# A change to a kernel

A Trainium2 kernel in raw Bass. Each change is traced through the code before it is run; then its result is given, and at the end why.

## The kernel

This version passes the check below. Parts that the changes do not touch are left out, as marked.

~~~python
from contextlib import ExitStack
import concourse.bass as bass
from concourse import mybir
F32 = mybir.dt.float32
F16 = mybir.dt.float16
BF16 = mybir.dt.bfloat16
I32 = mybir.dt.int32
U32 = mybir.dt.uint32
U8 = mybir.dt.uint8
ALU = mybir.AluOpType
ACT = mybir.ActivationFunctionType
AX = mybir.AxisListType
EPS_LN = 1e-5
EPS_SIGMA = 1e-8
MAGIC = 12582912.0
Q4 = (-8.0, 7.0)
Q8 = (-128.0, 127.0)
MASKED = -1e-32
class Uses:
    def __init__(self, order):
        self.bank, self.nth, self.per_batch = {}, {}, {}
        for name, bank in order:
            self.bank[name] = bank
            self.nth[name] = self.per_batch.get(bank, 0)
            self.per_batch[bank] = self.nth[name] + 1
    def before(self, name, n):
        return n * self.per_batch[self.bank[name]] + self.nth[name]
    def upto(self, name, n):
        return n * self.per_batch[self.bank[name]] + self.nth[name] + 1
def decoder_layer(nc, A, out, scr):
    BATCH, SEQ, DIM = A["x"].shape
    CTX = A["ctx"].shape[1]
    O3 = A["qkv_w"].shape[0]
    CH = O3 // 3
    HEADS = A["q_alpha"].shape[1]
    HD = CH // HEADS
    PT = SEQ // 2
    TILES = BATCH * 2
    C4 = DIM // 128
    OC = O3 // 128
    XD = A["Wq"].shape[1]
    XREP = DIM // XD
    KC = 6
    KT = CTX // KC
    EXPERTS, _, FF = A["W1"].shape
    SCALE = float(HD) ** -0.5
    INV_SQRT_DIM = float(DIM) ** -0.5
    assert PT == 112 and KT == 125 and DIM == 512 and HD == 16 and XD == 32 and EXPERTS == 8
    SLOT = 128
    PICKS = 2 * BATCH * SEQ
    FFN_TILES = PICKS // SLOT + EXPERTS
    FEWEST_TILES = PICKS // SLOT + 1
    SLICE = 240
    CAP = BATCH * SLICE
    CAP_TILES = CAP // SLOT
    assert SLICE > SEQ and CAP % SLOT == 0
    FC = FF // 128
    PIECE = C4 * 128 + DIM
    RING = 4
    NSTAGE = 2
    EACH = 2
    ATT = 16
    STEPS = ATT + 8
    SRING, PRING = 2, 3
    CTXT_AT = {0: 0, 1: 1, 4: 2, 8: 3, 10: 4, 11: 5}
    KV_AT = {12: 0, 14: 1}
    KVN_AT, COV_AT = 16, 18
    LN_AT = 13
    XT_AT = {15: 0, 16: 1}
    QKV_AT = {17: 0, 19: 1, 20: 2}
    CLIP_AT, VN_AT = 21, 22
    SPLIT_AT = {9: 0, 20: 1}
    EARLY = EACH * (BATCH - 2)
    order = []
    for q in range(STEPS):
        if q < ATT:
            order.append((("s", q), q % SRING))
        if 3 <= q < ATT + 3:
            order.append((("pt", q - 3), 2 + (q - 3) % 2))
        if q in (4, 12):
            order.append((("o", q // 8), 4))
        if q in (13, 21):
            order.append((("oT", q // 8 - 1), 3))
        if q in (14, 22):
            order.append((("pj", q // 8 - 1), 2))
    order += [(u, 5) for u in (("x2T", 0), ("x2T", 1), "q2", "y", "var", "qn", ("st", 0), ("st", 1), ("st", 2), "av",
                               "hT", ("wo", 0), ("wo", 1), ("x4T", 0), ("x4T", 1), "lg")]
    order += [(("ctxT", k), 6) for k in range(KC)] + [(u, 6) for u in (("kv", 0), ("kv", 1), "kvN", "C")]
    order += [(u, 7) for u in (("xT", 0), ("xT", 1), ("qkv", 0), ("qkv", 1), ("qkv", 2), "vN")]
    U = Uses(order)
    with ExitStack() as ctx:
        def sb(name, shape, dt):
            return ctx.enter_context(nc.sbuf_tensor(name, shape, dt))
        def sem(name):
            return ctx.enter_context(nc.semaphore(name))
        B = [ctx.enter_context(nc.psum_tensor(f"bank{i}", [128, 512], F32)) for i in range(8)]
# ... lines 97 to 128 left out
        boutb = sb("boutb", [PT, DIM], F32)
        gammab = sb("gammab", [PT, DIM], F32)
        betab = sb("betab", [PT, DIM], F32)
        brb = sb("brb", [PT, EXPERTS], F32)
        iota8 = sb("iota8", [PT, EXPERTS], F32)
# ... lines 134 to 145 left out
        w_exp = sb("w_exp", [128, 2, 2, FC, PIECE], F16)
# ... lines 147 to 150 left out
        WORK_WORDS = 9290
        class Region:
            def __init__(self, whole):
                self.whole, self.at = whole, 0
            def take(self, parts, n, dt=F32):
                words = n if dt in (F32, I32, U32) else (n + 1) // 2
                t = self.whole[0:parts, self.at:self.at + words]
                self.at += words
                assert self.at <= self.whole.shape[1], self.at
                return t if dt == F32 else t.bitcast(dt)
        lent = Region(w_exp[:, 1].rearrange("p a f n -> p (a f n)").bitcast(F32))
# ... lines 162 to 168 left out
        raw_at, q_at = lent.at, KC * DIM
# ... lines 170 to 172 left out
        x2n = lent.take(PT, 2 * DIM).rearrange("p (j c) -> p j c", j=2)
# ... lines 174 to 176 left out
        work = sb("work", [128, WORK_WORDS], F32)
        own = Region(work[:, :])
# ... lines 179 to 187 left out
        def tokens_last(region):
            return region.take(128, 2 * SEQ, F16).rearrange("p (o t) -> p o t", o=2)
        def tokens_first(region):
            return region.take(PT, 2 * CH, F16).rearrange("p (j c) -> p j c", j=2)
# ... lines 192 to 212 left out
        mv = own.take(PT, 16).rearrange("p (l j s) -> p l j s", l=4, j=2)
        ve = own.take(PT, 8).rearrange("p (l j) -> p l j", l=4)
        rstd = own.take(PT, 8).rearrange("p (l j) -> p l j", l=4)
# ... lines 216 to 228 left out
        idxf = own.take(PT, 4).rearrange("p (j e) -> p j e", j=2)
        prep = Region(lent.whole[:, raw_at:])
        qkv_raw = prep.take(128, OC * DIM).rearrange("p (t c) -> p t c", t=OC)
        wout_raw = prep.take(128, XREP * XD // 128 * DIM).rearrange("p (t c) -> p t c", t=DIM // 128)
        proj_raw = prep.take(128, DIM // 128 * CH).rearrange("p (t c) -> p t c", t=DIM // 128)
        prep2 = Region(lent.whole[:, q_at:q_at + C4 * CTX])
        qkv_int = prep2.take(128, OC * DIM, F16).rearrange("p (t c) -> p t c", t=OC)
        proj_int = prep2.take(128, DIM // 128 * CH).rearrange("p (t c) -> p t c", t=DIM // 128)
        ffn = Region(work[:, :])
        xg = ffn.take(128, 2 * DIM, F16)
        xgT = ffn.take(128, 8 * 128, F16).rearrange("p (c t) -> p c t", c=8)
        h32 = ffn.take(128, 2 * 512).rearrange("p (r n) -> p r n", r=2)
        hTh = ffn.take(128, FC * 128, F16).rearrange("p (f t) -> p f t", f=FC)
        hTl = ffn.take(128, FC * 128, F16).rearrange("p (f t) -> p f t", f=FC)
        ysb = ffn.take(128, DIM)
        more_stage = [ffn.take(128, PIECE) for _ in range(RING - NSTAGE)]
        allp = ffn.take(PT, TILES * 2 * EXPERTS).rearrange("p (t k e) -> p t k e", t=TILES, k=2)
        posy = ffn.take(PT, TILES * 2).rearrange("p (t k) -> p t k", t=TILES)
        total = ffn.take(PT, EXPERTS)
        tot_i = ffn.take(PT, EXPERTS, I32)
        tl = ffn.take(PT, EXPERTS)
        ends = [ffn.take(PT, EXPERTS) for _ in range(2)]
        base = ffn.take(PT, EXPERTS)
        shift = ffn.take(PT, EXPERTS)
        zsel = ffn.take(EXPERTS, EXPERTS)
        zsum = ffn.take(EXPERTS, 1)
        NTAB = FFN_TILES + 2
        tile_no = ffn.take(1, NTAB * EXPERTS).rearrange("p (t e) -> p t e", e=EXPERTS)
        past = ffn.take(1, NTAB * EXPERTS).rearrange("p (t e) -> p t e", e=EXPERTS)
        skip = ffn.take(1, EXPERTS)
        tile_f = ffn.take(1, NTAB)
        NOUT = 4
        fin = Region(work[:, :])
        y0 = fin.take(PT, NOUT * DIM).rearrange("p (r c) -> p r c", r=NOUT)
        y1 = fin.take(PT, NOUT * DIM).rearrange("p (r c) -> p r c", r=NOUT)
        rs = fin.take(PT, NOUT * DIM).rearrange("p (r c) -> p r c", r=NOUT)
        oo = fin.take(PT, NOUT * DIM).rearrange("p (r c) -> p r c", r=NOUT)
        crow = fin.take(2 * EXPERTS, DIM)
        coefT = stage[0:2 * EXPERTS].rearrange("p s n -> p (s n)")[:, 0:TILES * PT].rearrange("p (t n) -> p t n", t=TILES)
        coef = sb("coef", [PT, TILES, 2 * EXPERTS], F32)
        ssum = sb("ssum", [PT, TILES], F32)
        pos = sb("pos", [PT, TILES, 2], U32)
        posf = sb("posf", [PT, TILES, 2], F32)
        taken = sb("taken", [PT, EXPERTS], F32)
        first_place = sb("first_place", [PT, EXPERTS], F32)
        xg_tile = sb("xg_tile", [1, FFN_TILES + 2], I32)
        zero_at = sb("zero_at", [EXPERTS, 1], U32)
        tile_tab = sb("tile_tab", [1, EXPERTS + 1], I32)
        b1raw = sb("b1raw", [128, 128], F32)
        b1T = sb("b1T", [128, EXPERTS * FC], F32)
        print("left", nc.sbuf_bytes_remaining, own.at, ffn.at, fin.at, lent.at, raw_at, q_at, prep.at)
        loaded = sem("loaded")
        consts = sem("consts")
        prep_v = sem("prep_v")
        prep_p = sem("prep_p")
        ctx_loaded = sem("ctx_loaded")
        x_loaded = sem("x_loaded")
        stats = [sem(f"stats{k}") for k in range(4)]
        eps_added = [sem(f"eps_added{k}") for k in range(4)]
        rstd_ready = [sem(f"rstd_ready{k}") for k in range(4)]
        normed = [sem(f"normed{k}") for k in range(4)]
        xpb_ready = sem("xpb_ready")
        xh_ready = sem("xh_ready")
        kvc_ready = sem("kvc_ready")
        qkv_ready = sem("qkv_ready")
        vz_ready = sem("vz_ready")
        nb_ready = sem("nb_ready")
        exp_done = sem("exp_done")
        ra_ready = sem("ra_ready")
# ... lines 298 to 333 left out
        hs_ready = sem("hs_ready")
        y_placed = sem("y_placed")
        y_filled = sem("y_filled")
        y_drained = sem("y_drained")
        y_stored = sem("y_stored")
        crow_loaded = sem("crow_loaded")
        numbered = sem("numbered")
        b2_loaded = sem("b2_loaded")
        coef_filled = sem("coef_filled")
        coefT_ready = sem("coefT_ready")
        res_loaded = [sem(f"res_loaded{r}") for r in range(NOUT)]
        y_gathered = [sem(f"y_gathered{r}") for r in range(NOUT)]
        c_filled = sem("c_filled")
        c_drained = sem("c_drained")
        route = sem("route")
        out_stored = [sem(f"out_stored{r}") for r in range(NOUT)]
        vc = sem("vc")
        vx = sem("vx")
        VA_STEPS, VB_STEPS, VC_STEPS, VX_STEPS, VP_STEPS = 3, 2 * ATT, 12, 1, 3
        PREP_V = 5
        CONSTS = 26
        block = ctx.enter_context(nc.Block())
        x_rows = A["x"].rearrange("b (j p) c -> p b j c", p=PT)
        ctx_rows = A["ctx"].rearrange("b (k p) c -> p b k c", p=KT)
        res_rows = scr["res"].rearrange("(b j p) c -> p b j c", p=PT, j=2)
        res_all = scr["res"].rearrange("(t p) c -> p t c", p=PT)
        out_all = out.rearrange("(t p) c -> p t c", p=PT)
        xg_slices = scr["xg"].rearrange("(e b h p) c -> p e (b h) c", e=EXPERTS, b=BATCH, h=2)
        xg_all = scr["xg"].rearrange("(t p) c -> p t c", p=SLOT)
        y_all = scr["y"].rearrange("(t p) c -> p t c", p=SLOT)
        w1_all = A["W1"].rearrange("e (c p) (f m) -> p e f c m", p=128, m=128)
        w2_all = A["W2"].rearrange("e (f p) m -> p e f m", p=128)
        places = [stage[:, k, :] for k in range(NSTAGE)] + more_stage
        def load_piece(sp, e, f, k):
            sp.dma_start(places[k][:, 0:C4 * 128].rearrange("p (e f c m) -> p e f c m", e=1, f=1, c=C4),
                         w1_all[:, bass.ds(e, 1), bass.ds(f, 1)]).then_inc(piece_loaded[k], 16)
            sp.dma_start(places[k][:, C4 * 128:PIECE].unsqueeze(1).unsqueeze(1),
                         w2_all[:, bass.ds(e, 1), bass.ds(f, 1)]).then_inc(piece_loaded[k], 16)
        def row(name):
            v = A[name]
            return v.rearrange("c u -> u c") if len(v.shape) == 2 else v.rearrange("(u c) -> u c", u=1)
        def col(name):
            return A[name].rearrange("(c u) -> c u", u=1)
        def over(v, parts):
            return v.to_broadcast([parts, v.shape[1]])
        def wait_apart(eng, *waits):
            waits = [(s, eng.to_reg(value)) for s, value in waits]
            eng.wait_ge(loaded, LOADED)
            for s, value in waits:
                eng.wait_ge(s, value)
        by_head = "a h b c -> (a b c) h"
        loads = [
# ... lines 386 to 393 left out
            (boutb[:, :], over(row("bout"), PT)),
            (gammab[:, :], over(row("gamma"), PT)),
            (betab[:, :], over(row("beta"), PT)),
            (brb[:, :], over(row("br"), PT)),
            (wkv[:, :, 0:XD], A["Wk"].rearrange("(c p) d -> p c d", p=128)),
# ... lines 399 to 404 left out
            (wr[:, :, :], A["Wr"].rearrange("(c p) e -> p c e", p=128)),
        ]
        for i, name in enumerate(("q_alpha", "q_zp", "k_alpha", "k_zp", "v_alpha", "v_zp", "bias_q", "bias_k")):
            loads.append((headp[:, i:i + 1], A[name].rearrange("a h b c -> h (a b c)")))
        for i, name in enumerate(("attn_alpha", "attn_zp", "v_alpha", "q_alpha", "k_alpha")):
            loads.append((rowp[:, i, :], over(A[name].rearrange(by_head), PT)))
        LOADED = 16 * len(loads)
        def splits(n):
            return not isinstance(n, int) or n < BATCH - 2
        def first_tile(eng, e):
            return eng.value_load(tile_tab[0:1, bass.ds(e, 1)], min_val=0, max_val=FFN_TILES)
        def pipeline(eng, early, late, context, cross, place, project):
            def batch(n, b, cross_too=True, place_too=True, last=False):
                for q in range(STEPS + 1):
                    if q < STEPS:
                        early(q, n, b)
                    if q > 0:
                        context(q - 1, n, b)
                        if cross_too:
                            cross(q - 1, n - 1, 1 - b)
                        if place_too:
                            place(q - 1, n - 2, b)
                        if not last:
                            project(q - 1, n + 1, 1 - b)
                    if q < STEPS:
                        late(q, n, b)
            for q in range(STEPS):
                project(q, 0, 0)
            batch(0, 0, cross_too=False, place_too=False)
            batch(1, 1, place_too=False)
            with eng.Fori(1, BATCH // 2 - 1) as m:
                batch(2 * m, 0)
                batch(2 * m + 1, 1)
            batch(BATCH - 2, 0)
            batch(BATCH - 1, 1, last=True)
            for q in range(STEPS):
                place(q, BATCH - 2, 0)
                cross(q, BATCH - 1, 1)
            for q in range(STEPS):
                place(q, BATCH - 1, 1)
        @block.sync
        def _(sp):
            for k, (dst, src) in enumerate(loads):
                with nc.allow_non_contiguous_dma(reason="small parameter vectors"):
                    sp.dma_start(dst, src).then_inc(loaded, 16)
            def load_x(n):
                sp.dma_start(x_in.unsqueeze(1), x_rows[:, bass.ds(n, 1)]).then_inc(x_loaded, 16)
            def load_ctx(n):
                sp.dma_start(ctx_in.unsqueeze(1), ctx_rows[:, bass.ds(n, 1)]).then_inc(ctx_loaded, 16)
            def load_residual(n):
                sp.dma_start(xpb.unsqueeze(1), x_rows[:, bass.ds(n, 1)]).then_inc(xr_loaded, 16)
            def store_batch(n, b):
                sp.wait_ge(res_ready, n + 1)
                sp.dma_start(res_rows[:, bass.ds(n, 1)], x1s[b].unsqueeze(1)).then_inc(res_stored, 16)
            def load_early(i):
                for k in range(EACH):
                    sp.wait_ge(split_done, i)
                    load_piece(sp, 0, i + k, k)
            def fill_zeros(n, b):
                if not (isinstance(n, int) and n == 0):
                    sp.wait_ge(scattered, 64 * (n - 1))
                for h in range(2):
                    sp.dma_start(xg_slices[:, :, bass.ds(2 * n + h, 1), :].rearrange("p e u c -> p (e u) c"),
                                 zeros16[0:SLICE // 2, :].unsqueeze(1).to_broadcast([SLICE // 2, EXPERTS, 2 * DIM])).then_inc(zero_filled[b], 16)
            def batch(n, b, more_x=True, more=True, before=True):
                if before and more:
                    load_early(EACH * (n - 1))
                if more:
                    last = ("ctxT", KC - 1)
                    sp.wait_ge(filled[U.bank[last]], U.upto(last, n))
                    load_ctx(n + 1)
                if more_x:
                    sp.wait_ge(normed[0], n + 2)
                    load_x(n + 2)
                if before:
                    store_batch(n - 1, 1 - b)
                fill_zeros(n, b)
                if more:
                    sp.wait_ge(x1_ready, 2 * (n + 1))
                    load_residual(n + 1)
# ... lines 485 to 488 left out
            sp.dma_start(y_all[:, FEWEST_TILES:], zeros16[:, :].bitcast(F32).unsqueeze(1).to_broadcast(
                [SLOT, FFN_TILES - FEWEST_TILES, DIM])).then_inc(y_zeroed, 16)
            sp.wait_ge(normed[0], 1)
            load_x(1)
            batch(0, 0, before=False)
# ... lines 494 to 501 left out
            for f in range(EARLY, FC):
                sp.wait_ge(split_done, EARLY)
                if f % RING >= NSTAGE:
                    sp.wait_ge(scattered, 64 * BATCH)
                load_piece(sp, 0, f, f % RING)
            sp.wait_ge(res_stored, 16 * BATCH)
            with sp.Fori(1, EXPERTS) as e:
                with sp.Fori(0, FC // RING) as i:
                    for k in range(RING):
                        sp.wait_ge(split_done, e * FC + i * RING + k - (RING - 1))
                        load_piece(sp, e, i * RING + k, k)
            sp.wait_ge(routed, 1)
# ... lines 514 to 525 left out
        def _(pool):
# ... lines 527 to 563 left out
            def rstd_of(k, n):
                wait_apart(pool, (stats[k], n + 1))
                g.tensor_scalar(ve[:, k], mv[:, k, :, 1], EPS_LN, None, ALU.add).then_inc(eps_added[k], 1)
                pool.wait_ge(eps_added[k], n + 1)
                g.tensor_tensor(rstd[:, k], ve[:, k], powm[0:PT, :], ALU.pow).then_inc(rstd_ready[k], 1)
            def split_piece(w, e, f):
                k = f % RING
                before = EARLY // NSTAGE if k < NSTAGE else 0
                i = before + e * (FC // RING) + f // RING - EARLY // RING
                wait_apart(pool, (piece_loaded[k], 32 * i + 32))
                g.tensor_scalar(w[:, 0, f, :], places[k], 1.0, 0.0, ALU.mult, ALU.add).then_inc(high_done, 1)
                wait_apart(pool, (high_done, e * FC + f + 1))
                g.tensor_tensor(w[:, 1, f, :], places[k], w[:, 0, f, :], ALU.subtract).then_inc(split_done, 1)
            def project(q, n, b):
                if q == LN_AT:
                    rstd_of(0, n)
            def context(q, n, b):
                pass
            def early(q, n, b):
                if q == 1:
                    pool.wait_ge(xr_loaded, 16 * (n + 1))
                    for j in range(2):
                        last = g.tensor_tensor(xpb[:, j], xpb[:, j], projb[:, :], ALU.add)
                    last.then_inc(xpb_ready, 1)
                if q in (15, 23):
                    if q == 15:
                        pool.wait_ge(xpb_ready, n + 1)
                    u = ("pj", q // 8 - 1)
                    pool.wait_ge(drained[U.bank[u]], U.upto(u, n))
                    j = q // 8 - 1
                    g.tensor_tensor(x1s[b][:, j], x1s[b][:, j], xpb[:, j], ALU.add).then_inc(x1_ready, 1)
            def late(q, n, b):
                q -= 1
                if 0 <= q < ATT:
                    if q >= PRING:
                        u = ("pt", q - PRING)
                        pool.wait_ge(filled[U.bank[u]], U.upto(u, n))
                    wait_apart(pool, (ra_ready, n * ATT + q + 1))
                    for h in range(2):
                        H = 2 * (q % 8) + h
                        last = g.tensor_scalar(Pb[0:PT, q % PRING, h], Eb[0:PT, q % PRING, h],
                                               ra[:, q, h:h + 1], zH[:, H:H + 1], ALU.mult, ALU.add)
                    last.then_inc(affine_done, 1)
            def cross(q, n, b):
                if q == 0:
                    rstd_of(1, n)
                if q == 1:
                    pool.wait_ge(x1_ready, 2 * (n + 1))
                    for j in range(2):
                        last = g.tensor_tensor(x2[:, j], x1s[b][:, j], boutb[:, :], ALU.add)
                    last.then_inc(x1b_ready, 1)
                if q == 6:
                    pool.wait_ge(drained[U.bank["var"]], U.upto("var", n))
                    g.tensor_tensor(sg, vr, powh[0:PT, :], ALU.pow).then_inc(sg_ready, 1)
                if q == 16:
                    rstd_of(2, n)
                if q == 17:
                    rstd_of(3, n)
                if q in SPLIT_AT and splits(n):
                    k = SPLIT_AT[q]
                    f = bass.ds(EACH * n + k, 1)
                    wait_apart(pool, (high_done, EACH * n + k + 1))
                    g.tensor_tensor(w_exp[:, 0, 1, f, :], stage[:, k:k + 1, :], w_exp[:, 0, 0, f, :],
                                    ALU.subtract).then_inc(split_done, 1)
            def place(q, n, b):
                if q == 5:
                    wait_apart(pool, (placed, n + 1), (zero_filled[b], 16 * (n - b) + 32), (xs_ready, n + 1))
                    for j in range(2):
                        for k in range(2):
                            g.indirect_dma_start(scr["xg"], bass.IndirectOffsetOnAxis(ap=place_now[:, j, k:k + 1], axis=0),
                                                 xs[:, j], None).then_inc(scattered, 16)
            pipeline(pool, early, late, context, cross, place, project)
            for i in range(EARLY, FC):
                split_piece(w_exp[:, 0], 0, i)
            pool.wait_ge(placed, BATCH)
            g.iota(tile_no, pattern=[[1, FFN_TILES + 2], [0, EXPERTS]], base=0, channel_multiplier=0,
                   allow_small_or_imprecise_dtypes=True).then_inc(numbered, 1)
            def split_expert(e, place, first):
                if not first:
                    wait_apart(pool, (y_filled, first_tile(pool, e - 1)))
                for f in range(FC):
                    split_piece(w_exp[:, place], e, f)
            split_expert(1, 1, True)
            pool.wait_ge(routed, 1)
            with pool.Fori(1, EXPERTS // 2) as m:
                for place in range(2):
                    split_expert(2 * m + place, place, False)
            pool.wait_ge(y_zeroed, 16)
            pool.wait_ge(y_placed, 1)
            wait_apart(pool, (y_stored, 16 * first_tile(pool, EXPERTS)))
            g.indirect_dma_start(crow[0:EXPERTS, :], None, scr["y"],
                                 bass.IndirectOffsetOnAxis(ap=zero_at[:, :], axis=0)).then_inc(crow_loaded, 16)
            for i in range(TILES):
                r = i % NOUT
                if i >= NOUT:
                    pool.wait_ge(c_drained, i - NOUT + 1)
# ... lines 660 to 663 left out
        def _(act):
# ... lines 665 to 667 left out
            def open_(u, n):
                act.wait_ge(filled[U.bank[u]], U.upto(u, n))
                return B[U.bank[u]]
            def copy_out(u, n, dst, src):
                act.wait_ge(filled[U.bank[u]], U.upto(u, n))
                s.activation(dst, src, ACT.Copy).then_inc(drained[U.bank[u]], 1)
# ... lines 674 to 688 left out
            def context(q, n, b):
                if q in CTXT_AT and CTXT_AT[q] % 2 == 0:
                    k = CTXT_AT[q]
                    copy_out(("ctxT", k), n, ctxT[:, :, k * KT:(k + 1) * KT],
                             B[6][:, 0:4 * KT].rearrange("p (c t) -> p c t", c=C4))
                if q in KV_AT:
                    h = KV_AT[q]
                    bank = open_(("kv", h), n)
                    s.activation(kvT[:, h * CTX // 2:(h + 1) * CTX // 2], bank[0:2 * XD, 0:CTX // 2], ACT.Identity,
                                 bias=bkv[:, 0:1], accum_out=ksum[:, h:h + 1]).then_inc(drained[6], 1)
                if q == KVN_AT:
                    copy_out("kvN", n, kvN[:, :, 0:2 * XD], B[6][0:KT, 0:KC * 2 * XD].rearrange("p (k d) -> p k d", k=KC))
            def early(q, n, b):
                if 4 <= q < ATT + 4 and q % 2 == 0:
                    u = ("pt", q - 4)
                    if q - 4 >= PRING:
                        act.wait_ge(av_done, n * ATT + q - 4 - PRING + 1)
                    bank = open_(u, n)
                    s.activation(ptb[:, (q - 4) % PRING].rearrange("p k h t -> p (k h t)"), bank[0:PT, 0:4 * PT],
                                 ACT.Identity, bias=nmagic[0:PT, 0:1]).then_inc(drained[U.bank[u]], 1)
                if q in (14, 22):
                    copy_out(("oT", q // 8 - 1), n, oT, B[3][:, 0:2 * PT].rearrange("p (c t) -> p c t", c=2))
            def late(q, n, b):
                if q < ATT:
                    u = ("s", q)
                    act.wait_ge(nb_ready, n * ATT + q + 1)
                    if q >= PRING:
                        act.wait_ge(affine_done, n * ATT + q - PRING + 1)
                    bank = open_(u, n)
                    for h in range(2):
                        H = 2 * (q % 8) + h
# ... lines 720 to 722 left out
                    last.then_inc(drained[U.bank[u]], 1)
            def cross(q, n, b):
                if q in SPLIT_AT and splits(n):
                    k = SPLIT_AT[q]
                    act.wait_ge(piece_loaded[k], 32 * (n + 1))
                    s.activation(w_exp[:, 0, 0, bass.ds(EACH * n + k, 1), :], stage[:, k:k + 1, :], ACT.Copy)\
                        .then_inc(high_done, 1)
                if q == 2:
                    copy_out(("x2T", 0), n, x2T[:, :, 0:PT], B[5][:, 0:4 * PT].rearrange("p (c t) -> p c t", c=C4))
                if q == 4:
                    bank = open_("q2", n)
                    s.activation(q2, bank[0:XD, 0:SEQ], ACT.Identity, bias=bq2[:, 0:1]).then_inc(drained[5], 1)
                if q == 8:
                    copy_out("qn", n, qn, B[5][0:XD, 0:SEQ])
                if 9 <= q < 12:
                    a = q - 9
                    bank = open_(("st", a), n)
                    for k in (2 * a, 2 * a + 1):
                        last = s.activation(E2[0:KT, k], bank[0:KT, k % 2 * SEQ:(k % 2 + 1) * SEQ], ACT.Exp,
                                            bias=mbias[:, bass.ds(n * KC + k, 1)])
                    last.then_inc(drained[5], 1)
                if q == 13:
                    copy_out("hT", n, hdT, B[5][0:XD, 0:SEQ])
                if q == 19:
                    copy_out(("x4T", 0), n, x2T[:, :, 0:PT], B[5][:, 0:4 * PT].rearrange("p (c t) -> p c t", c=C4))
                    act.wait_ge(scattered, 64 * n)
                    for j in range(2):
                        last = s.activation(xs[:, j, 0:DIM], x2n[:, j], ACT.Copy)
                    last.then_inc(xsh_ready, 1)
                if q == 23:
                    act.wait_ge(mlg_ready, n + 1)
                    for j in range(2):
                        last = s.activation(pe8[:, j], lg[:, j], ACT.Exp, bias=mlg[:, j:j + 1],
                                            accum_out=psum8[:, j:j + 1])
                    last.then_inc(pe_ready, 1)
            def place(q, n, b):
                pass
# ... lines 760 to 764 left out
            def load_xg(i):
                at = act.value_load(xg_tile[0:1, bass.ds(i, 1)], min_val=0, max_val=EXPERTS * CAP_TILES - 1)
                act.dma_start(xg.unsqueeze(1), xg_all[:, bass.ds(at, 1)]).then_inc(xg_loaded, 16)
            load_xg(0)
            act.wait_ge(xT_filled, 1)
# ... lines 770 to 790 left out
        def _(pe):
            t = nc.tensor
            def close(mm, u):
                mm.then_inc(filled[U.bank[u]], 1)
            def open_(u, n):
                pe.wait_ge(drained[U.bank[u]], U.before(u, n))
                return B[U.bank[u]]
# ... lines 798 to 819 left out
            def project(q, n, b):
                if q in XT_AT:
                    j = XT_AT[q]
                    if j == 0:
                        pe.wait_ge(normed[0], n + 1)
                    bank = open_(("xT", j), n)
                    for c in range(C4):
# ... lines 827 to 845 left out
            def context(q, n, b):
                if q in CTXT_AT:
                    k = CTXT_AT[q]
                    if k == 0:
                        pe.wait_ge(ctx_loaded, 16 * (n + 1))
                    bank = open_(("ctxT", k), n)
                    for c in range(C4):
                        last = t.transpose(bank[:, c * KT:(c + 1) * KT], ctx_in[:, k, c * 128:(c + 1) * 128],
                                           ident[0:KT, 0:KT])
                    close(last, ("ctxT", k))
                if q in KV_AT:
                    h = KV_AT[q]
                    bank = open_(("kv", h), n)
                    for c in range(C4):
                        last = t.matmul(bank[0:2 * XD, 0:CTX // 2], wkv[:, c, :],
                                        ctxT[:, c, h * CTX // 2:(h + 1) * CTX // 2], start=(c == 0), stop=(c == C4 - 1))
                    close(last, ("kv", h))
                if q == KVN_AT:
                    wait_apart(pe, (drained[6], U.before("kvN", n)), (kvc_ready, n + 1))
                    for k in range(KC):
                        last = t.transpose(B[6][0:KT, k * 2 * XD:(k + 1) * 2 * XD], kvT[:, k * KT:(k + 1) * KT],
                                           ident[0:2 * XD, 0:2 * XD])
                    close(last, "kvN")
                if q == COV_AT:
                    bank = open_("C", n)
                    for k in range(KC):
                        last = t.matmul(bank[0:XD, 0:XD], kvN[:, k, 0:XD], kvN[:, k, 0:XD], start=(k == 0), stop=(k == KC - 1))
                    close(last, "C")
            def early(q, n, b):
                pass
            def late(q, n, b):
# ... lines 877 to 886 left out
                if 3 <= q < ATT + 3:
                    bank = open_(("pt", q - 3), n)
                    pe.wait_ge(p_ready, n * ATT + q - 3 + 1)
                    for k in range(2):
                        for h in range(2):
# ... lines 892 to 894 left out
                if 4 <= q < ATT + 4:
# ... lines 896 to 904 left out
                    for h in range(2):
                        H = 2 * (r % 8) + h
# ... lines 907 to 924 left out
                if q in (14, 22):
# ... lines 926 to 930 left out
                    close(last, ("pj", j))
            def cross(q, n, b):
                if q in (2, 3):
                    j = q - 2
                    if j == 0:
                        pe.wait_ge(normed[1], n + 1)
                    bank = open_(("x2T", j), n)
                    for c in range(C4):
# ... lines 939 to 999 left out
            def place(q, n, b):
                if q == 1:
                    pe.wait_ge(batch_marked, n + 1)
                    if isinstance(n, int) and n >= BATCH - 2:
                        pe.wait_ge(drained[4], 2 * BATCH)
                    else:
                        pe.wait_ge(drained[4], U.before(("o", 0), n + 2))
                    for j in range(2):
                        for i in range(j + 1):
                            t.matmul(B[4][0:PT, 8 * j:8 * j + 8], (tri16 if i == j else ones16)[0:PT, 0:PT], marks[:, i],
                                     start=(i == 0), stop=(i == j))
                    for i in range(2):
                        last = t.matmul(B[4][0:PT, 16:24], ones16[0:PT, 0:PT], marks[:, i], start=(i == 0), stop=(i == 1))
                    last.then_inc(place_filled, 1)
            pipeline(pe, early, late, context, cross, place, project)
            def transpose_xg(i):
                pe.wait_ge(xg_loaded, 16 * (i + 1))
                pe.wait_ge(xT_ready, i)
                for c in range(8):
                    last = t.transpose(B[4][:, :].bitcast(F16)[:, c * 128:(c + 1) * 128], xg[:, c * 128:(c + 1) * 128], ident16[:, :])
                last.then_inc(xT_filled, 1)
# ... lines 1021 to 1025 left out
            with pe.Fori(0, EXPERTS // 2) as m:
                for place in range(2):
                    e, w = 2 * m + place, w_exp[:, place]
                    wait_apart(pe, (split_done, e * FC + FC))
                    with pe.Fori(first_tile(pe, e), first_tile(pe, e + 1)) as i:
                        pe.wait_ge(xT_ready, i + 1)
# ... lines 1032 to 1061 left out
        def _(dve):
            v = nc.vector
            class Chain:
                def __init__(self, s, n, per_batch):
                    self.s, self.base, self.k = s, n * per_batch, 0
                def __call__(self, ins, plain=False):
                    self.k += 1
                    ins.then_inc(self.s, 1)
                    if plain:
                        wait_apart(dve, (self.s, self.base + self.k))
                    else:
                        dve.wait_ge(self.s, self.base + self.k)
            prep = sem("prep_chain")
            chained = [0]
            def link(ins):
                chained[0] += 1
                ins.then_inc(prep, 1)
                dve.wait_ge(prep, chained[0])
            dve.wait_ge(loaded, LOADED)
            dve.wait_ge(consts, CONSTS)
# ... lines 1082 to 1126 left out
            def stats_of(k, n, link, src):
                for j in range(2):
                    last = v.bn_stats(st6[:, k, j], src[:, j])
                link(last, plain=True)
                for j in range(2):
                    last = v.bn_aggr(mv[:, k, j], st6[:, k, j])
                last.then_inc(stats[k], 1)
            def norm(k, n, dst, src):
                dve.wait_ge(rstd_ready[k], n + 1)
                for j in range(2):
                    last = v.tensor_scalar(dst[:, j], src[:, j], mv[:, k, j, 0:1], rstd[:, k, j:j + 1],
                                           ALU.subtract, ALU.mult)
                last.then_inc(normed[k], 1)
            def open_(u, n):
                dve.wait_ge(filled[U.bank[u]], U.upto(u, n))
                return B[U.bank[u]]
            chains = {}
            def project(q, n, b):
# ... lines 1145 to 1151 left out
                if q in XT_AT:
# ... lines 1153 to 1155 left out
                    v.tensor_tensor(xl[:, :, t], B[7][:, 0:4 * PT].rearrange("p (c t) -> p c t", c=C4), xh[:, :, t],
                                    ALU.subtract).then_inc(drained[7], 1)
                if q == CLIP_AT:
                    dve.wait_ge(drained[7], U.upto(("qkv", 2), n))
# ... lines 1160 to 1175 left out
            def context(q, n, b):
                if q in CTXT_AT and CTXT_AT[q] % 2 == 1:
                    k = CTXT_AT[q]
                    bank = open_(("ctxT", k), n)
                    v.tensor_copy(ctxT[:, :, k * KT:(k + 1) * KT],
                                  bank[:, 0:4 * KT].rearrange("p (c t) -> p c t", c=C4)).then_inc(drained[6], 1)
                if q == KVN_AT - 1:
                    dve.wait_ge(drained[6], U.upto(("kv", 1), n))
                    Chain(vx, n, VX_STEPS)(v.scalar_tensor_tensor(kshift, ksum[:, 0:1], ksum[:, 1:2], kneg[:, :], ALU.add, ALU.mult))
                    v.tensor_scalar(kvT, kvT, kshift[:, 0:1], None, ALU.add).then_inc(kvc_ready, 1)
                if q == COV_AT:
                    v.tensor_copy(covC, open_("C", n)[0:XD, 0:XD]).then_inc(drained[6], 1)
            def early(q, n, b):
                if q == 0:
                    chains["vb"] = Chain(vb, n, VB_STEPS)
                if 4 <= q < ATT + 4 and q % 2 == 1:
                    u = ("pt", q - 4)
                    if q - 4 >= PRING:
                        dve.wait_ge(av_done, n * ATT + q - 4 - PRING + 1)
                    bank = open_(u, n)
                    v.tensor_scalar(ptb[:, (q - 4) % PRING].rearrange("p k h t -> p (k h t)"), bank[0:PT, 0:4 * PT],
                                    -MAGIC, None, ALU.add).then_inc(drained[U.bank[u]], 1)
                if 2 <= q < ATT + 2:
                    dve.wait_ge(affine_done, n * ATT + q - 2 + 1)
                    P = Pb[0:PT, (q - 2) % PRING]
                    v.tensor_scalar(P, P, MAGIC + Q8[0], MAGIC + Q8[1], ALU.max, ALU.min).then_inc(p_ready, 1)
                if q in (12, 20):
                    bank = open_(("o", q // 8 - 1), n)
                    v.tensor_tensor(o32.rearrange("p (h d) -> p h d", d=HD),
                                    bank[0:PT, 0:CH].rearrange("p (h d) -> p h d", d=HD),
                                    oscale[:, :].unsqueeze(2).to_broadcast([PT, HEADS, HD]),
                                    ALU.mult).then_inc(drained[4], 1)
                if q in (15, 23):
                    j = q // 8 - 1
                    bank = open_(("pj", j), n)
                    if not (isinstance(n, int) and n == 0):
                        dve.wait_ge(res_stored, 16 * (n - 1))
                    v.tensor_tensor(x1s[b][:, j], bank[0:PT, :], palpha[:, :], ALU.mult).then_inc(drained[2], 1)
            def late(q, n, b):
                link = chains["vb"]
                if 1 <= q < ATT + 1:
                    H = slice(2 * ((q - 1) % 8), 2 * ((q - 1) % 8) + 2)
# ... lines 1218 to 1221 left out
                if q < ATT:
                    bank = open_(("s", q), n)
                    H = slice(2 * (q % 8), 2 * (q % 8) + 2)
                    link(v.tensor_reduce(mx[:, q], bank[0:PT, 0:2 * SEQ].rearrange("p (h t) -> p h t", h=2), AX.X, ALU.max))
                    v.tensor_tensor(nb[:, q], mx[:, q], ncH[:, H], ALU.mult).then_inc(nb_ready, 1)
                if q == STEPS - 1:
                    assert link.k == VB_STEPS, link.k
            def cross(q, n, b):
                if q == 0:
                    chains["vc"] = Chain(vc, n, VC_STEPS)
                    dve.wait_ge(x1_ready, 2 * (n + 1))
                    stats_of(1, n, chains["vc"], x1s[b])
                link = chains["vc"]
                if q == 1:
                    norm(1, n, x2n, x1s[b])
                if q == 3:
                    v.tensor_copy(x2T[:, :, PT:SEQ], open_(("x2T", 1), n)[:, 0:4 * PT].rearrange("p (c t) -> p c t", c=C4))\
# ... lines 1239 to 1259 left out
                    last.then_inc(drained[5], 1)
                if q in (14, 15):
                    j = q - 14
                    if j == 0:
                        dve.wait_ge(x1b_ready, n + 1)
                    bank = open_(("wo", j), n)
                    v.tensor_tensor(x2[:, j], bank[0:PT, :], x2[:, j], ALU.add).then_inc(drained[5], 1)
                if q == 16:
                    dve.wait_ge(drained[5], U.upto(("wo", 1), n))
                    stats_of(2, n, link, x2)
                if q == 17:
                    norm(2, n, x2n, x2)
                    dve.wait_ge(normed[2], n + 1)
                    stats_of(3, n, link, x2n)
                    for j in range(2):
                        last = v.tensor_tensor(x1s[b][:, j], x2[:, j], x2n[:, j], ALU.add)
                    last.then_inc(res_ready, 1)
                if q == 18:
                    norm(3, n, x2n, x2n)
                    dve.wait_ge(normed[3], n + 1)
                    for j in range(2):
                        last = v.tensor_tensor(x2n[:, j], x2n[:, j], gammab[:, :], ALU.mult)
                    link(last)
                    for j in range(2):
                        last = v.tensor_tensor(x2n[:, j], x2n[:, j], betab[:, :], ALU.add)
                    last.then_inc(xn4_ready, 1)
                if q == 20:
                    v.tensor_copy(x2T[:, :, PT:SEQ], open_(("x4T", 1), n)[:, 0:4 * PT].rearrange("p (c t) -> p c t", c=C4))\
                        .then_inc(drained[5], 1)
                    dve.wait_ge(xsh_ready, n + 1)
                    for j in range(2):
                        last = v.tensor_tensor(xs[:, j, DIM:2 * DIM], x2n[:, j], xs[:, j, 0:DIM], ALU.subtract)
                    last.then_inc(xs_ready, 1)
                if q == 22:
                    v.tensor_tensor(lg, open_("lg", n)[0:PT, 0:2 * EXPERTS].rearrange("p (j e) -> p j e", j=2),
                                    brb[:, :].unsqueeze(1).to_broadcast([PT, 2, EXPERTS]), ALU.add).then_inc(drained[5], 1)
                    dve.wait_ge(drained[5], U.upto("lg", n))
                    v.tensor_reduce(mlg, lg, AX.X, ALU.max, negate=True).then_inc(mlg_ready, 1)
                if q == 23:
                    dve.wait_ge(pe_ready, n + 1)
                    link(v.reciprocal(pr8, psum8))
                    for j in range(2):
                        last = v.tensor_scalar(prob[:, j], pe8[:, j], pr8[:, j:j + 1], None, ALU.mult)
# ... lines 1303 to 1315 left out
                    last.then_inc(picked, 1)
                    assert link.k == VC_STEPS, link.k
            def place(q, n, b):
                if q == 0:
                    chains["vp"] = Chain(vp, n, VP_STEPS)
                    two = pick[:, bass.ds(2 * n, 2)]
                    dve.wait_ge(picked, n + 1)
                    v.tensor_tensor(marks, two[:, :, 0, :], two[:, :, 1, :], ALU.add).then_inc(batch_marked, 1)
                link = chains["vp"]
                if q == 2:
                    wait_apart(dve, (place_filled, n + 1))
                    link(v.tensor_tensor(slot, B[4][0:PT, 0:16].rearrange("p (j e) -> p j e", j=2),
                                         taken[:, :].unsqueeze(1).to_broadcast([PT, 2, EXPERTS]), ALU.add))
                    v.tensor_tensor(taken[:, :], taken[:, :], B[4][0:PT, 16:24], ALU.add).then_inc(place_drained, 1)
                if q == 3:
                    two = pick[:, bass.ds(2 * n, 2)]
                    for k in range(2):
                        last = v.tensor_tensor(prod[:, :, k], two[:, :, k, :], slot, ALU.mult)
                    link(last)
                    link(v.tensor_reduce(posf[:, bass.ds(2 * n, 2), :], prod, AX.X, ALU.add))
                    wait_apart(dve, (scattered, 64 * n))
                    v.tensor_copy(place_now, posf[:, bass.ds(2 * n, 2), :]).then_inc(placed, 1)
                    assert link.k == VP_STEPS, link.k
            pipeline(dve, early, late, context, cross, place, project)
            routing = [0]
            def link(ins, plain=False):
                routing[0] += 1
                ins.then_inc(route, 1)
                if plain:
                    wait_apart(dve, (route, routing[0]))
                else:
                    dve.wait_ge(route, routing[0])
# ... lines 1348 to 1388 left out
            def drain_xT(i):
                dve.wait_ge(xT_filled, i + 1)
                v.tensor_copy(xgT, B[4][:, :].bitcast(F16).rearrange("p (c t) -> p c t", c=8)).then_inc(xT_ready, 1)
            dve.wait_ge(routed, 1)
            drain_xT(0)
            with dve.Fori(0, first_tile(dve, EXPERTS)) as i:
                for g in range(4):
# ... lines 1396 to 1400 left out
                    dve.wait_ge(hh_ready, 4 * i + g + 1)
                    v.tensor_tensor(hTl[:, fs], h, hTh[:, fs], ALU.subtract).then_inc(hs_ready, 1)
                drain_xT(i + 1)
                dve.wait_ge(y_filled, i + 1)
# ... lines 1405 to 1416 left out
_INS = {
# ... lines 1418 to 1428 left out
def kernel(**inputs):
# ... lines 1430 to 1435 left out
    for short, name in _INS.items():
        a = _np.ascontiguousarray(inputs[name])
        arrays[f"in_{short}_dram"] = a
        args[short] = nc.dram_tensor(f"in_{short}_dram", a.shape, _mybir.dt.from_np(a.dtype), kind="ExternalInput").ap()
# ... lines 1440 to 1447 left out
    scr = {k: nc.dram_tensor(f"scr_{k}", shape, dt, kind="Internal").ap() for k, (shape, dt) in scratch.items()}
    out = nc.dram_tensor("out_0_dram", (tokens, dim), _mybir.dt.float32, kind="ExternalOutput").ap()
# ... lines 1450 to 1453 left out
~~~

## The check

Each version is built for the chip and then run in the instruction-level simulator with its race detector on. The run must end, and the outputs must be finite and agree with the reference within bounds. A version can fail by a data race, a semaphore race, a deadlock, NaN or inf, wrong values, a read of memory that it has not written, or a refusal by the build. The simulator fills memory that was never written with NaN and refuses most reads of bytes that still belong to an earlier tile. The race detector takes semaphore waits and drains, with what follows from them, as order. Queue order serves between TensorE's matmuls and transposes, except in the row-tile case below; on another engine it does not order a compute instruction's write after an earlier compute instruction's read, whatever the distance. It also counts as data races, when nothing orders them, two engines on one PSUM bank and 32-partition quadrant, reads included; two matmuls from different row tiles of one tiling mode into one bank and quadrant; and two Pool instructions in which different Q7 cores both read or both write the same 16 partitions, the cores being counted from each operand's start partition. A wait on an engine's compute instruction covers its earlier compute instructions. Most reads of SBUF or PSUM bytes last written under another tensor's name are refused, padding included.

## Change 1, to the kernel above

~~~diff
--- before.py
+++ after.py
@@ -69,6 +69,8 @@
     XT_AT = {15: 0, 16: 1}
     QKV_AT = {17: 0, 19: 1, 20: 2}
     CLIP_AT, VN_AT = 21, 22
+    CROSS_STEPS = 24
+    CROSS_AT = list(range(24))
     SPLIT_AT = {9: 0, 20: 1}
     EARLY = EACH * (BATCH - 2)
     order = []
@@ -349,7 +351,7 @@
         out_stored = [sem(f"out_stored{r}") for r in range(NOUT)]
         vc = sem("vc")
         vx = sem("vx")
-        VA_STEPS, VB_STEPS, VC_STEPS, VX_STEPS, VP_STEPS = 3, 2 * ATT, 12, 1, 3
+        VA_STEPS, VB_STEPS, VC_STEPS, VX_STEPS, VP_STEPS = 3, 2 * ATT, 11, 1, 3
         PREP_V = 5
         CONSTS = 26
         block = ctx.enter_context(nc.Block())
@@ -420,8 +422,9 @@
                         early(q, n, b)
                     if q > 0:
                         context(q - 1, n, b)
-                        if cross_too:
-                            cross(q - 1, n - 1, 1 - b)
+                        for c in range(CROSS_STEPS):
+                            if cross_too and CROSS_AT[c] == q - 1:
+                                cross(c, n - 1, 1 - b)
                         if place_too:
                             place(q - 1, n - 2, b)
                         if not last:
@@ -437,7 +440,7 @@
                 batch(2 * m + 1, 1)
             batch(BATCH - 2, 0)
             batch(BATCH - 1, 1, last=True)
-            for q in range(STEPS):
+            for q in range(CROSS_STEPS):
                 place(q, BATCH - 2, 0)
                 cross(q, BATCH - 1, 1)
             for q in range(STEPS):
@@ -633,11 +636,11 @@
                             g.indirect_dma_start(scr["xg"], bass.IndirectOffsetOnAxis(ap=place_now[:, j, k:k + 1], axis=0),
                                                  xs[:, j], None).then_inc(scattered, 16)
             pipeline(pool, early, late, context, cross, place, project)
-            for i in range(EARLY, FC):
-                split_piece(w_exp[:, 0], 0, i)
             pool.wait_ge(placed, BATCH)
             g.iota(tile_no, pattern=[[1, FFN_TILES + 2], [0, EXPERTS]], base=0, channel_multiplier=0,
                    allow_small_or_imprecise_dtypes=True).then_inc(numbered, 1)
+            for i in range(EARLY, FC):
+                split_piece(w_exp[:, 0], 0, i)
             def split_expert(e, place, first):
                 if not first:
                     wait_apart(pool, (y_filled, first_tile(pool, e - 1)))
@@ -1275,13 +1278,14 @@
                         last = v.tensor_tensor(x1s[b][:, j], x2[:, j], x2n[:, j], ALU.add)
                     last.then_inc(res_ready, 1)
                 if q == 18:
-                    norm(3, n, x2n, x2n)
-                    dve.wait_ge(normed[3], n + 1)
-                    for j in range(2):
-                        last = v.tensor_tensor(x2n[:, j], x2n[:, j], gammab[:, :], ALU.mult)
-                    link(last)
-                    for j in range(2):
-                        last = v.tensor_tensor(x2n[:, j], x2n[:, j], betab[:, :], ALU.add)
+                    for j in range(2):
+                        last = v.scalar_tensor_tensor(x2n[:, j], x2n[:, j], mv[:, 3, j, 0:1], gammab[:, :],
+                                                      ALU.subtract, ALU.mult)
+                    last.then_inc(normed[3], 1)
+                    wait_apart(dve, (normed[3], n + 1), (rstd_ready[3], n + 1))
+                    for j in range(2):
+                        last = v.scalar_tensor_tensor(x2n[:, j], x2n[:, j], rstd[:, 3, j:j + 1], betab[:, :],
+                                                      ALU.mult, ALU.add)
                     last.then_inc(xn4_ready, 1)
                 if q == 20:
                     v.tensor_copy(x2T[:, :, PT:SEQ], open_(("x4T", 1), n)[:, 0:4 * PT].rearrange("p (c t) -> p c t", c=C4))\
~~~

### Trace

1. Hunks in order.
 - `CROSS_STEPS = 24` and `CROSS_AT = list(range(24))`: plain Python tables.
 - `VC_STEPS` 12 to 11: base of the `vc` chain.
 - `pipeline`: `cross` is called through `CROSS_AT`.
 - Tail loop: `range(STEPS)` becomes `range(CROSS_STEPS)`.
 - Pool: the `iota` into `tile_no` and its `placed` wait move ahead of the `split_piece` loop for f from EARLY to FC-1. Touches `work`, `numbered`, `high_done`, `split_done`.
 - DVE `cross(18)`: `norm(3)`, a multiply by `gammab` and an add of `betab` become two pairs of `scalar_tensor_tensor`. Touches `x2n`, `mv[:, 3]`, `rstd[:, 3]`, `normed[3]`, `rstd_ready[3]`, `xn4_ready`.

2. Pipeline. ATT = 16, so STEPS = 24. For q = 1 the inner loop finds only c = 0, since `CROSS_AT[0] == 0`; for q = 13 it finds c = 12; for q = 24 it finds c = 23. Each is called once, in the old place between `context` and `place`. The tail runs q = 0..23 for both `place` and `cross`, as before. The emitted stream is unchanged.

3. The `vc` chain. The old q = 18 held one `link(last)`, which is gone; the new code calls no `link`. The count falls by one, from 12 to 11, and the base becomes n * 11. The end of q = 23 asserts `link.k == VC_STEPS`. Some links lie in left-out lines of `cross`, but the diff does not touch them, so 11 agrees. For n = 0 the waits run 1..11 and for n = 1 they run 12..22.

4. Arithmetic at q = 18. Old: ((x - mean) * rstd) * gamma + beta. New: (x - mean) * gamma, then * rstd + beta. These agree up to rounding. The operands are all SBUF: tensors `x2n` and `gammab` or `betab`, starting at partition 0 over PT = 112 rows, and a `[PT, 1]` scalar. All are F32. Start quadrants match, so the two-input hang does not arise. The form is the one `kshift` already uses, with two tensors and a scalar. Legal.

5. Waits lost with the removed block. `norm(3)` began with `dve.wait_ge(rstd_ready[k], n + 1)`. Pool increments that only after `wait_apart(pool, (stats[k], n + 1))`, and `stats[3]` is incremented by the last `bn_aggr(mv[:, k, j], ...)` on DVE. So the old wait ordered the write of `mv[:, 3]` before its read. In the new code `rstd_ready[3]` is waited on only after the first pair. The question is what orders the first pair's read of `mv[:, 3, j, 0:1]` after `bn_aggr`.

6. DVE stream for the tail, n = 7 if BATCH is 8 (the batch count is not printed, but CAP % 128 == 0 needs a multiple of 8). In `cross(17)`: `norm(2)`; wait `normed[2]` >= 8; `bn_stats` twice with a `plain` link; `bn_aggr` twice, `stats[3]` to 8; two `tensor_tensor` into `x1s[b]`, `res_ready` to 8. Then `place(18, BATCH - 2)`, where DVE acts only for q = 0, 2 and 3, so nothing. Then `cross(18)`: the first `scalar_tensor_tensor`, reading `mv[:, 3, 0, 0:1]`. No DVE wait lies between `bn_aggr` and this read. The last wait before it is the `plain` link on `bn_stats`, which precedes `bn_aggr` and does not cover it.

7. Could queue order stand in? The Trainium skill's VectorE page says the pipeline flush between ops is not a visibility fence: a same-engine read after a write needs a semaphore, and a `[P,1]` statistic used as the very next op's scalar was measured stale. It also says one intervening op removes that measured effect. Two 512-element adds intervene here, so stale values on silicon are unlikely. The check's detector, however, counts semaphore waits and drains as order, and no drain is printed. The kernel's own style agrees: DVE waits on its own `picked` many ops later, and Pool waits on its own `xpb_ready` at q = 15.

8. A middle trip, for cross with n = 2 inside batch 3. Between `cross(17)` and `cross(18)` DVE runs `project(17)`, `late(18)`, `early(19)` and `context(18)`. `early(19)` waits on `av_done` and on `pt` 15, which PE fills from `p_ready` of q = 17, before `cross(17)`. `context(18)` waits on bank `C`, whose chain comes from `kvc_ready` at q = 15. None of these descends from `stats[3]`. `project` is partly left out on DVE and PE, so a wait there cannot be excluded; the tail of step 6 does not run it.

9. The same gap for `x2n`. The adds in `cross(17)` read `x2n[:, j]`, and the first new op writes `x2n[:, j]` in place. The old wait on `rstd_ready[3]` descended from `bn_aggr`, which precedes those adds, so even it did not strictly cover them; this pair is not a clean product of the change. The new code has no wait at all there. The `mv` pair is the one that the change newly uncovers.

10. Second pair: `wait_apart(dve, (normed[3], n + 1), (rstd_ready[3], n + 1))`. It covers the first pair's write of `x2n` and Pool's write of `rstd[:, 3]`. Pool's next write of `rstd[:, 3]` waits for the next `stats[3]`, a later DVE instruction whose completion covers this read. Closed. Pool's `rstd_of(3)` reads `mv` while DVE reads it: two reads, no conflict.

11. The moved `iota`. `tile_no` lies in `work`, sharing bytes with the layer's buffers. Formerly the splits came first; those for f % RING >= 2 waited on pieces that SP loads only after `scattered` reached 64 * BATCH. Now only `placed` >= BATCH precedes the write, while the last scatters may still read `xs` and `place_now`. With FC = 16 and BATCH = 8 (inferred), `tile_no` starts near word 7009. What the layer keeps there is in left-out lines, so an overlap with `xs` stays open. No deadlock: `placed` comes from DVE's last `place(3)`, which needs `scattered` of earlier batches, already issued by Pool.

12. Weighing. The pipeline, the chain count and the operand forms hold. The unguarded read of `mv[:, 3]` after `bn_aggr` exists on every schedule in the tail, with no wait between; the `iota` overlap is only possible. Values would probably still be right, so the expected failure is the detector's report of an unordered write and read on DVE. The doubt is whether the detector grants queue order to a same-engine read after a write at that distance.

Verdict before the run: it fails with a data race (chance of passing: 32 in 100).

### Result

The version failed with a data race.

~~~text
RaceCondition: Single-core race (core 0)
READ(work) without proper synchronization with prior op WRITE(work) which is DVE instruction #316, but this READ is only synchronized with DVE instructions through #315.
Prior Instruction I-8347 : DVE BNStatsAggregate wait:S[vc]>=R[DVE_val_6_8343] out=[dt.float32@work_set+9001:[[9290, 112], [1, 2]]] in=[dt.float32@work_set+8977:[[9290, 112], [1, 6]]] 
Current Instruction I-8356 : DVE TensorScalarPtr out=[dt.float32@w_exp_set+30182:[[32768, 112], [1, 512]]] in=[dt.float32@w_exp_set+30182:[[32768, 112], [1, 512]], dt.float32@work_set+9001:[[9290, 112], [1, 1]], dt.float32@gammab_set:[[512, 112], [1, 512]]] op0=AluOpType.subtract reverse0=False op1=AluOpType.mult reverse1=False apply_transpose=False is_tensor_scalar_addr=False is_scalar_tensor_tensor=True is_tensor_tensor_scan=False negate_second_output=False 
~~~

## Trying a fix

Steps 5 and 6 already found this fault: I-8347, the `bn_aggr` that is DVE #316, writes `mv` at work+9001, and I-8356 reads it covered only through #315. A repair must wait past `bn_aggr`. `res_ready` serves, and also covers the `x2n` adds of step 9.

~~~diff
--- before.py
+++ after.py
@@ -1279,4 +1279,5 @@
                     last.then_inc(res_ready, 1)
                 if q == 18:
+                    dve.wait_ge(res_ready, n + 1)
                     for j in range(2):
                         last = v.scalar_tensor_tensor(x2n[:, j], x2n[:, j], mv[:, 3, j, 0:1], gammab[:, :],
~~~

The last add of `cross(17)` raises `res_ready` to n + 1 after both `bn_aggr` instructions, so the wait covers the `mv` writes and the adds' reads of `x2n`. The next increment comes later on DVE, after the wait, so the count is safe and no deadlock arises. The remaining risk is the moved `iota`: `tile_no` may overlap bytes of `work` that the last scatters still read, which the first race could have hidden. Chance of passing: 77 in 100.

The patched version passed the check.

The run confirms that `dve.wait_ge(res_ready, n + 1)` cures the `mv` race in the check; the patched version was not run on a chip. The wait also covers the reads of `x2n` by the two adds. A wait on `stats[3]` would cover `mv` alone. The `x2n` pair is not proven to be a fault of its own.

## Why change 1 failed

The deciding rule is the check's: semaphore waits and drains make order. Before the change, `norm(3, n, x2n, x2n)` began with `dve.wait_ge(rstd_ready[k], n + 1)`, which descended from `stats[3]` through Pool's `rstd_of`; the change moved that wait behind the first pair. At least the other `bn_aggr` and two adds intervene, so harm on a chip is unlikely but not settled; not run.

The trace in hindsight. The forecast of a data race was right. Steps 5, 6 and 8 decided it and hold. Step 11's word 7009 recounts correctly with FC = 16 and BATCH = 8. Its overlap question rested on left-out lines; the patched version keeps the moved `iota`, and the check reports nothing there. Step 9's `x2n` pair stood in the kernel before the change, where the check did not report it, and no printed line says why; the patched version covers it. Step 8 allowed for left-out `project` lines. The message does not say which trip it caught; eight numbers lie between the two instructions where the tail prints three, so it was likely a batch trip.

To carry over. When a change delays or drops a wait on another engine's result, check whether that wait also ordered this engine's own earlier accesses, such as the `bn_aggr` write of a mean that a fused VectorE op now reads before the wait.
